# A change to a kernel

A Trainium2 kernel in raw Bass. Each change is traced through the code before it is run; then its result is given, and at the end why.

## The inputs

From the reference program:

~~~python
kernel_name = 'mk_seq_postln_d2_jaxref_r8_d3d2a6'
~~~

The reference program's inputs, by name, type and shape:

~~~text
L0_attn_x: float32 [2, 512, 512]
L0_attn_w_qkv: float32 [512, 768]
L0_attn_w_o: float32 [512, 512]
L0_ffn_bases: int8 [4, 512, 512]
L0_ffn_alphas: float32 [4, 512, 1]
L1_attn_in_proj_w: float32 [18560, 512]
L1_attn_conv_w: float32 [10240, 1, 4]
L1_attn_conv_b: float32 [10240]
L1_attn_dt_bias: float32 [128]
L1_attn_A_log: float32 [128]
L1_attn_D: float32 [128]
L1_attn_norm_w: float32 [8192]
L1_attn_out_w: float32 [512, 8192]
L1_ffn_base_W: float32 [512, 512]
L1_ffn_gate_W: float32 [28, 512]
L1_ffn_lora_A: float32 [28, 8, 512]
L1_ffn_lora_B: float32 [28, 512, 8]
~~~

## The kernel

This version passes the check below. Parts that the changes do not touch are left out, as marked.

~~~python
from contextlib import ExitStack
import numpy as np
import concourse.bass as bass
from concourse import mybir
F32 = mybir.dt.float32
F32R = mybir.dt.float32r
BF16 = mybir.dt.bfloat16
I8 = mybir.dt.int8
U32 = mybir.dt.uint32
ALU = mybir.AluOpType
ACT = mybir.ActivationFunctionType
AX_X = mybir.AxisListType.X
P = 128
SEQS, SEQ, DIM = 2, 512, 512
CHUNKS = SEQS * SEQ // P
# ... lines 16 to 24 left out
SSM_HEADS, HEAD_P, STATE, GROUPS, TAPS = 128, 64, 128, 8, 4
INNER = SSM_HEADS * HEAD_P
UNIT_HEADS = SSM_HEADS // GROUPS // 2
UNIT = UNIT_HEADS * HEAD_P
UT = UNIT // P
GROUP_W = INNER // GROUPS
STEPS = 2 * CHUNKS
# ... lines 32 to 39 left out
    def sb(self, name, shape, dt=F32, side=None):
        return self.ctx.enter_context(self.nc.sbuf_tensor(name, shape, dt, side=side))
    def ps(self, name, shape, dt=F32):
        return self.ctx.enter_context(self.nc.psum_tensor(name, shape, dt))
    def sem(self, name):
        return self.ctx.enter_context(self.nc.semaphore(name))
def wait(eng, sem, value):
    if not (isinstance(value, int) and value <= 0):
        eng.wait_ge(sem, value)
# ... lines 49 to 52 left out
def over(ap, n):
    p, a = ap.shape
    return ap.unsqueeze(2).to_broadcast([p, a, n])
# ... lines 56 to 60 left out
def attention(nc, d, keep):
    with ExitStack() as ctx:
# ... lines 63 to 105 left out
        k_done, exp_done, pv_done = n.sem("key_scores"), n.sem("exp_done"), n.sem("pv_done")
# ... lines 107 to 146 left out
        with nc.Block() as block:
            @block.sync
            def _(sp):
# ... lines 150 to 156 left out
                sp.dma_start(alphas[:].rearrange("p q o -> p (q o)"),
                             d["alphas"].to_broadcast([P, QUANT * DIM])).then_inc(in_q, 16)
# ... lines 159 to 162 left out
            def _(pe):
# ... lines 164 to 188 left out
                def for_maxima(b, par, u, it_next):
                    qc, heads = UNITS[u]
                    wide = (qc + 1) * P
                    for i, r in enumerate(heads):
                        if i == 2:
                            pe.wait_ge(rows_done, it_next + 1)
                        rows = slice(ROWS * (r % 2), ROWS * (r % 2) + ROWS)
# ... lines 196 to 202 left out
                def key_scores(it, par, r):
                    rows = slice(ROWS * (r % 2), ROWS * (r % 2) + ROWS)
                    if r % 2 == 0:
                        pe.wait_ge(*out_of(it, ("qm", r // 2)))
                    for u, unit in enumerate(k_units(r)):
                        wait(pe, exp_done, it * HEADS_K + r * 3 + u - 2)
# ... lines 209 to 214 left out
                def values(it, par, r):
                    pe.wait_ge(exp_done, it * HEADS_K + r * 3 + 3)
# ... lines 217 to 278 left out
            def _(act):
# ... lines 280 to 291 left out
                def body(it, par):
# ... lines 293 to 295 left out
                    def exps(r):
                        wait(act, pv_done, it * REP + r - 1)
                        for u, unit in enumerate(k_units(r)):
                            act.wait_ge(k_done, it * HEADS_K + r * 3 + u + 1)
                            wide = 2 * P if u == 2 else 4 * P
                            act.activation(probsT[:, r % 2, u * 512:u * 512 + wide], pK[:, u, 0:wide], ACT.Exp,
                                           scale=SCALE).then_inc(exp_done, 1)
# ... lines 303 to 311 left out
            def _(dve):
                dve.wait_ge(in_q, 32)
                done = 0
                for k in range(KT):
                    for q in range(QUANT):
# ... lines 317 to 319 left out
                        dve.tensor_tensor(dst, alphas[:, q], bases[:, k, q], ALU.mult).then_inc(weight, 1)
# ... lines 321 to 325 left out
                for k in range(KT):
                    dve.wait_ge(wo_high, k + 1)
                    dve.tensor_tensor(wo_parts[1][:, k], wo[:, k], wo_parts[0][:, k].bitcast(F32), ALU.subtract).then_inc(wo_low, 1)
# ... lines 329 to 342 left out
                def rows(it, par):
                    dve.wait_ge(*out_of(it, AHEAD[-1]))
                    high, low = qs[:, par, :, :, MAX_AT], qs[:, par, :, :, MAX_AT + 1]
                    dve.tensor_scalar(high, top[:], -1.0, None, ALU.mult).then_inc(max_high, 1)
                    dve.wait_ge(max_high, it + 2)
                    dve.scalar_tensor_tensor(low, top[:], -1.0, high.bitcast(F32), ALU.mult, ALU.subtract).then_inc(max_done, 1)
                def normalise(it):
# ... lines 350 to 357 left out
                    dve.tensor_tensor(dst.rearrange("p c (r e) -> p c r e", r=REP),
                                      o[:, :, 0:HD].rearrange("p (c r) e -> p c r e", r=REP),
                                      inv[:].rearrange("p (c r) -> p c r", r=REP).unsqueeze(3).to_broadcast([P, CPS, REP, HD]),
                                      ALU.mult).then_inc(norm_done, 1)
# ... lines 362 to 380 left out
            def _(pool):
# ... lines 382 to 397 left out
                def rotate(it, par):
# ... lines 399 to 405 left out
                    co = cos[:].unsqueeze(2).to_broadcast(shape)
                    si = sin[:].unsqueeze(2).to_broadcast(shape)
# ... lines 408 to 411 left out
                    for n_, (a, t) in enumerate(((even, co), (odd, si), (even, si), (odd, co))):
                        pool.tensor_tensor(prod[:, n_], a, t, ALU.mult).then_inc(rope, 1)
                    pool.wait_ge(rope, base + 4)
                    for at, (a, b, op) in enumerate(((0, 1, ALU.subtract), (2, 3, ALU.add))):
# ... lines 416 to 427 left out
                    pool.tensor_tensor(q_high, q_in.unsqueeze(2).to_broadcast([P, CPS * REP, 2, HD]),
                                       one[:].unsqueeze(1).to_broadcast([P, CPS * REP, 2, HD]), ALU.mult).then_inc(rope, 1)
                    pool.tensor_tensor(k_high, k_rot[:].unsqueeze(2).to_broadcast([P, CPS, 4, HD]),
                                       one[:, 0:1].unsqueeze(1).to_broadcast([P, CPS, 4, HD]), ALU.mult).then_inc(rope, 1)
# ... lines 432 to 434 left out
                    pool.tensor_tensor(q_low, q_in, q_high[:, :, 0].bitcast(F32), ALU.subtract).then_inc(rope, 1)
                    pool.tensor_tensor(k_low, k_rot[:].unsqueeze(2).to_broadcast([P, CPS, 2, HD]),
                                       k_high[:, :, 0:4:2].bitcast(F32), ALU.subtract).then_inc(rope, 1)
# ... lines 438 to 440 left out
                    pool.tensor_tensor(placed, src[:, :, (REP + 1) * HD:].unsqueeze(2).to_broadcast([P, CPS, REP, HD]),
                                       one[:, 0:1].unsqueeze(1).to_broadcast([P, CPS, REP, HD]), ALU.mult).then_inc(v_placed, 1)
                pool.wait_ge(in_tab, 32)
                bodies(pool, rotate)
class Plan:
    def __init__(self):
        self.first = [("x", j, 0) for j in range(UT)] + [("bc", 0, 0), ("bc", 0, 1), ("bc", 1, 0)]
        self.steps = []
        for k in range(STEPS):
            c, half = k % CHUNKS, k // CHUNKS
            ev = [] if half else [("cb", c)]
# ... lines 452 to 456 left out
        flat = [e for ev in self.steps for e in ev]
        self.fills = len(flat)
        self.convs = sum(e[0] != "cb" for e in flat)
    def events(self, g, k, last):
        fill = len(self.first) + self.fills * g + sum(len(e) for e in self.steps[:k])
        conv = len(self.first) + self.convs * g + sum(e[0] != "cb" for ev in self.steps[:k] for e in ev)
        out = []
        for e in self.steps[k]:
# ... lines 465 to 467 left out
            conv = conv + (e[0] != "cb")
        return out
    def emptied(self, g, k, i, sems):
        flat = [(kk, x) for kk, ev in enumerate(self.steps) for x in ev]
# ... lines 472 to 474 left out
        if p < 0:
            g, p = g - 1, p + len(flat)
        kk, event = flat[p]
        if event[0] == "cb":
            return sems["cb"], g * CHUNKS + event[1] + 1
# ... lines 480 to 483 left out
    def conv_parity(self, k, e):
        assert self.convs % 2 == 0
        at = [x for ev in self.steps[:k] for x in ev if x[0] != "cb"]
        return (len(self.first) + len(at) + [x for x in self.steps[k] if x[0] != "cb"].index(e)) % 2
    def ready(self, g, k, event):
# ... lines 489 to 491 left out
        if k < 0:
            count, k = count - self.convs, k + STEPS
        flat = [(kk, x) for kk, ev in enumerate(self.steps) for x in ev if x[0] != "cb"]
        return count + flat.index((k, event)) + 1
PLAN = Plan()
class Front:
    def __init__(self, nc, n):
# ... lines 499 to 507 left out
        self.cumB = n.sb("cum_all", [P, UNIT_HEADS, P])
        self.tab = n.sb("tables_in", [P, 3, CHUNKS, 2 * UNIT_HEADS])
        self.skip = n.sb("skip_in", [P, 2 * UNIT_HEADS])
# ... lines 511 to 513 left out
        self.in_staged, self.in_cum, self.in_tables = n.sem("in_staged"), n.sem("in_cum"), n.sem("in_tables")
# ... lines 515 to 522 left out
    def to_raw(self, sp, what, g, ahead, j):
        tile = slice(j * KT * P, (j + 1) * KT * P)
# ... lines 525 to 530 left out
    def group_tables(self, sp, tables, last, skips, g, ahead):
        first = (g + ahead) * 2 * UNIT_HEADS
        heads = slice(first, first + 2 * UNIT_HEADS) if isinstance(first, int) else bass.ds(first, 2 * UNIT_HEADS)
        for i in range(2):
            sp.dma_start(self.tab[:, i], tables[:, i, :, heads]).then_inc(self.in_tables, 16)
        sp.dma_start(self.tab[:, 2], last[:, :, heads].to_broadcast([P, CHUNKS, 2 * UNIT_HEADS])).then_inc(self.in_tables, 16)
        sp.dma_start(self.skip[:], indexed(skips, g, ahead).to_broadcast([P, 2 * UNIT_HEADS])).then_inc(self.in_tables, 16)
    def cums(self, sp, cum_rows, g, k, ahead=0):
        sp.dma_start(self.cumB[:].rearrange("p h t -> p (h t)"),
                     indexed(cum_rows[:, k // CHUNKS, k % CHUNKS], g, ahead).to_broadcast([P, UNIT_HEADS * P])
                     ).then_inc(self.in_cum, 16)
    def project(self, pe, event, bank, unit, group):
# ... lines 543 to 548 left out
        cols = slice(b * SEQ, (b + 1) * SEQ)
        split_product(pe, self.p_mix[:, bank], [lambda k, i=i: w[:, i, j, k] for i in range(2)],
                      [lambda k, x=x: x[:, k, cols] for x in (self.x_high, self.x_low)], KT).then_inc(self.mix_done, 1)
    def last_tap(self, act, event, fill, index, bank, par, half):
# ... lines 553 to 556 left out
        act.activation(self.conv[:, par], self.p_mix[:, bank], ACT.Identity, bias=w[:, TAPS:TAPS + 1],
                       scale=w[:, TAPS - 1:TAPS]).then_inc(self.tap_first, 1)
    def activate(self, act, event, index, par):
        kind, j, b = event
        cols = slice(b * SEQ, (b + 1) * SEQ)
# ... lines 562 to 564 left out
    def run_taps(self, dve, event, index, bank, par, half):
# ... lines 566 to 568 left out
        for back in range(1, TAPS):
            if back > 1:
                dve.wait_ge(self.taps, index * (TAPS - 1) + back - 1)
            m = dve.scalar_tensor_tensor(self.conv[:, par, back:], self.p_mix[:, bank, 0:SEQ - back],
                                         w[:, TAPS - 1 - back:TAPS - back], self.conv[:, par, back:],
                                         ALU.mult, ALU.add)
# ... lines 575 to 581 left out
    def x_low_part(self, pool, unit, j):
        pool.wait_ge(self.x_w_high, unit * UT + j + 1)
        pool.tensor_tensor(self.wx[:, 1, j], self.raw[:, j % 2], self.wx[:, 0, j].bitcast(F32),
                           ALU.subtract).then_inc(self.x_w_split, 1)
    def bc_low_part(self, pool, g, j):
        pool.wait_ge(self.bc_w_high, g * 2 + j + 1)
        pool.tensor_tensor(self.wbc[:, 1, j], self.raw[:, j], self.wbc[:, 0, j].bitcast(F32),
                           ALU.subtract).then_inc(self.bc_w_split, 1)
def layer0_tail(nc, d, keep):
    with ExitStack() as ctx:
# ... lines 592 to 627 left out
        def source(stage, c, k):
            if stage == 0:
                b, cc = divmod(c, CPS)
# ... lines 631 to 633 left out
        with nc.Block() as block:
            @block.sync
            def _(sp):
# ... lines 637 to 649 left out
                for u in range(2 * GROUPS):
                    sp.dma_start(keep["cum_dram"][u].rearrange("c h t -> h c t"),
                                 cum[u * UNIT_HEADS:(u + 1) * UNIT_HEADS, :].rearrange("h (c t) -> h c t", c=CHUNKS)
# ... lines 653 to 661 left out
            def _(pe):
# ... lines 663 to 696 left out
                for b in range(SEQS):
                    cols = slice(b * SEQ, (b + 1) * SEQ)
# ... lines 699 to 709 left out
            def _(act):
# ... lines 711 to 737 left out
                act.activation(dt[:], both, ACT.Identity, bias=head_small[:, 0:1]).then_inc(soft, 1)
# ... lines 739 to 741 left out
                act.activation(dabs[:], dabs[:], ACT.Exp, scale=-1.0).then_inc(soft, 1)
                act.wait_ge(soft, 3)
                act.activation(dabs[:], dabs[:], ACT.Ln, bias=1.0).then_inc(soft, 1)
                act.activation(head_small[:, 2:3], head_small[:, 1:2], ACT.Exp).then_inc(soft, 1)
# ... lines 746 to 755 left out
            def _(dve):
                dve.memset(neg_half[:], -0.5).then_inc(const2, 1)
                dve.memset(ones[:], 1.0).then_inc(const2, 1)
                def residual(i):
                    stage, c = divmod(i, CHUNKS)
# ... lines 761 to 770 left out
                def norm(i):
                    stage, c = divmod(i, CHUNKS)
                    dst = x0 if stage == 0 else acc
                    dve.wait_ge(rstd_done, i + 1)
                    dve.tensor_scalar(dst[:, c], dst[:, c], mv[:, i, 0:1], rstd[:, i:i + 1],
                                      ALU.subtract, ALU.mult).then_inc(norm_done, 1)
                def low_part(i):
# ... lines 778 to 784 left out
                    dve.tensor_tensor(low, pT[:, i % 2].rearrange("p (k t) -> p k t", k=KT), high.bitcast(F32),
                                      ALU.subtract).then_inc(flip_out, 1)
                low_part(0)
                for i in range(2 * CHUNKS):
# ... lines 789 to 798 left out
                    elif i == CHUNKS + 1:
                        dve.wait_ge(w_dt_high, 1)
                        dve.tensor_tensor(dt_low[:], w_dt[:], dt_high[:].bitcast(F32), ALU.subtract).then_inc(w_dt_low, 1)
# ... lines 802 to 814 left out
                dve.tensor_scalar(dabs[:], dt[:], head_small[:, 2:3], -1.0, ALU.mult, ALU.mult).then_inc(stats_done, 1)
                dve.wait_ge(stats_done, 4 * CHUNKS + 1)
                dve.wait_ge(const2, 2)
                for c in range(CHUNKS):
                    cols = slice(c * P, (c + 1) * P)
                    dve.tensor_tensor_scan(cum[:, cols], ones[:], dabs[:, cols], 0.0, ALU.mult, ALU.add).then_inc(scan, 1)
                for i in range(2, len(PLAN.first)):
                    channel(i)
            @block.gpsimd
            def _(pool):
                pool.wait_ge(const2, 2)
                for i in range(2 * CHUNKS):
                    if 2 <= i < 2 + KT:
                        k = i - 2
                        pool.wait_ge(w_lin_high, k + 1)
                        pool.tensor_tensor(w_parts[1][1][:, k], wq_t[:, k], w_parts[1][0][:, k].bitcast(F32),
                                           ALU.subtract).then_inc(w_lin_low, 1)
                    pool.wait_ge(var_done, i + 1)
                    pool.tensor_tensor(rstd[:, i:i + 1], ve[:, i:i + 1], neg_half[:], ALU.pow).then_inc(rstd_done, 1)
                    if 1 <= i <= UT:
                        front.x_low_part(pool, 0, i - 1)
                    elif UT < i <= UT + 2:
                        front.bc_low_part(pool, 0, i - 1 - UT)
def mixer(nc, d, keep):
    with ExitStack() as ctx:
        n = Named(nc, ctx)
        ident, acc, front = keep["ident"], keep["acc"], keep["front"]
        x_high, x_low, staged, small = front.x_high, front.x_low, front.staged, front.small
        X, BC, cumB, tab, skip, p_mix = front.X, front.BC, front.cumB, front.tab, front.skip, front.p_mix
        wg = n.sb("w_gate", [P, 2, KT, UNIT], F32R)
        wo = n.sb("w_out", [P, 2, UT, DIM], F32R)
        Btok = n.sb("b_tokens", [P, CHUNKS, STATE])
        cb = n.sb("cb", [P, CHUNKS, P])
        causal = n.sb("causal", [P, P])
# ... lines 849 to 854 stand in the diff
        state = n.sb("state", [P, UNIT_HEADS, HEAD_P])
        xtok = n.sb("x_tokens", [P, UNIT_HEADS, HEAD_P])
        xs = n.sb("x_to_state", [P, UNIT_HEADS, HEAD_P])
        xdt = n.sb("x_dt", [P, UNIT_HEADS, HEAD_P])
        xskip = n.sb("x_skip", [P, UNIT_HEADS, HEAD_P])
        sg = n.sb("silu_gate", [P, UNIT])
        y = n.sb("y", [P, 2, UNIT])
        ssq = n.sb("sum_squares", [P, 2, CHUNKS])
        mean_sq = n.sb("mean_square", [P, CHUNKS, 2])
        rms = n.sb("inv_rms", [P, CHUNKS])
        neg_half = n.sb("neg_half3", [P, 1])
        yT = n.sb("yT", [P, 2, UT, P], F32R)
        half_out = keep["attn"][:].rearrange("p c g n -> p (c g n)").rearrange("p (c n) -> p c n", c=CHUNKS)
        p_gate = n.ps("p_gate", [P, 512])
        p_out, p_intra, p_inter = n.ps("p_out", [P, 512]), n.ps("p_intra", [P, 512]), n.ps("p_inter", [P, 512])
        p_state, p_flip = n.ps("p_state", [P, 512]), n.ps("p_flip", [P, 512])
        in_staged, in_cum, in_tables, in_small = front.in_staged, front.in_cum, front.in_tables, front.in_small
        mix_done, taps, conv_done = front.mix_done, front.taps, front.conv_done
        const3 = n.sem("const3")
        gate_high, gate_split = n.sem("gate_high"), n.sem("gate_split")
# ... lines 875 to 881 stand in the diff
        cb_done = n.sem("cb_done")
        inter_done, carried_done = n.sem("inter_done"), n.sem("carried_done")
        st_done, state_steps, state_done = n.sem("st_done"), n.sem("state_steps"), n.sem("state_done")
        skip_sum = n.sem("skip_sum")
        intra_done, y_sum, y_done = n.sem("intra_done"), n.sem("y_sum"), n.sem("y_done")
        sq_done, ms_done, rms_done = n.sem("sq_done"), n.sem("ms_done"), n.sem("rms_done")
        out_done, out_free, both_done = n.sem("out_done"), n.sem("out_free"), n.sem("both_done")
        def carries(c):
            return c % CPS != 0
        def feeds(c):
            return c % CPS != CPS - 1
        PER_HALF = SEQS * (CPS - 1)
        def n_carries(g, k):
            return g * (2 * PER_HALF) + sum(carries(i % CHUNKS) for i in range(k))
        def n_feeds(g, k):
            return g * (2 * PER_HALF) + sum(feeds(i % CHUNKS) for i in range(k))
        def step(g, k):
            return g * STEPS + k
        def flip_index(g, k, back):
            s = step(g, k)
            if back:
                return 2 * s + (1 if isinstance(s, int) and s == GROUPS * STEPS - 1 else 2)
            return 0 if isinstance(s, int) and s == 0 else 2 * s - 1
        def groups(eng, body):
            body(0, True, False)
            with eng.Fori(1, GROUPS - 1) as g:
                body(g, False, False)
            body(GROUPS - 1, False, True)
        with nc.Block() as block:
            @block.sync
            def _(sp):
                def group(g, first, last):
                    for k in range(STEPS):
# ... lines 915 to 921 stand in the diff
                            front.to_stage(sp, d["w_out"][:, half], g, 0)
                        if k == 1 and not last:
                            sp.wait_ge(conv_done, PLAN.ready(g, 0, ("bc", 1, 1)))
                            front.load_bc_small(sp, d["bc_small"], g, 1)
                        if k == 2 and not last:
                            sp.wait_ge(group_done, g * 3 + 2)
                            front.group_tables(sp, keep["table_dram"], keep["last_dram"], d["skip"], g, 1)
                        if c == 2 and not (last and half):
                            sp.wait_ge(out_split, g * 2 + half + 1)
                            front.to_stage(sp, d["w_gate"][:, 1 - half], g, half)
                        if 2 <= c < 2 + UT and not (last and half):
                            unit = g * 2 + half + 1
                            if c < 4 and half:
                                sp.wait_ge(front.bc_w_split, g * 2 + 4)
                            else:
                                sp.wait_ge(front.x_w_split, unit * UT + max(c - 3, 0))
                            front.to_raw(sp, d["w_x"][:, 1 - half], g, half, c - 2)
                        if k == CHUNKS - 1 and not last:
                            sp.wait_ge(front.x_w_split, (g * 2 + 2) * UT)
                            for j in range(2):
                                front.to_raw(sp, d["w_bc"], g, 1, j)
                        if c == CPS + 1 and not last:
                            sp.wait_ge(conv_done, PLAN.ready(g, k - 2, ("x", UT - 1, 1)))
                            front.unit_small(sp, d["unit_small"][:, half], g, 1, half)
                groups(sp, group)
            @block.tensor
            def _(pe):
                freed = {"taps": taps, "cb": cb_done}
                def flip_x(g, k):
                    cols = slice(k % CHUNKS * P, (k % CHUNKS + 1) * P)
                    wait(pe, flip_out, flip_index(g, k, False))
# ... lines 953 to 955 left out
                def flip_y(g, k):
                    s = step(g, k)
# ... lines 958 to 962 left out
                def project_out(g, k):
                    s, half = step(g, k), k // CHUNKS
# ... lines 965 to 970 left out
                def group(g, first, last):
                    for k in range(STEPS):
                        half, c = divmod(k, CHUNKS)
                        s = step(g, k)
                        cols = slice(c * P, (c + 1) * P)
# ... lines 976 to 992 left out
                        if not (first and k == 0):
                            flip_y(g if k else g - 1, (k - 1) % STEPS)
                        if carries(c):
                            pe.wait_ge(state_done, n_feeds(g, k))
# ... lines 997 to 999 left out
                        for i, (e, fill, _) in enumerate(PLAN.events(g, k, last)):
                            if e[0] == "cb":
# ... lines 1002 to 1004 left out
                        if not (first and k == 0):
                            project_out(g if k else g - 1, (k - 1) % STEPS)
                        if feeds(c):
                            pe.wait_ge(xs_done, n_feeds(g, k) + 1)
                            if half == 0:
                                pe.wait_ge(cb_done, g * CHUNKS + c + 1)
                            wait(pe, state_done, n_feeds(g, k))
# ... lines 1012 to 1015 left out
                        pe.wait_ge(decay_done, s + 1)
                        pe.wait_ge(xdt_done, s + 1)
                        wait(pe, y_sum, s)
                        for h in range(UNIT_HEADS):
                            m = pe.matmul(p_intra[:, h * HEAD_P:(h + 1) * HEAD_P], decay[:, k % 2, h], xdt[:, h],
                                          start=True, stop=True)
                        m.then_inc(intra_done, 1)
                groups(pe, group)
                flip_y(GROUPS - 1, STEPS - 1)
                project_out(GROUPS - 1, STEPS - 1)
            @block.scalar
            def _(act):
                def gate_high_part(unit):
                    act.wait_ge(in_staged, unit * 32 + 16)
                    for k in range(KT):
                        act.activation(wg[:, 0, k], staged[:, k], ACT.Copy).then_inc(gate_high, 1)
                def out_high_part(unit, half):
                    act.wait_ge(in_staged, unit * 32 + 32)
                    for j in range(UT):
                        at_ = UT * (TAPS + 1) + j
                        act.activation(wo[:, 0, j], staged[:, j], ACT.Copy, scale=small[:, half, at_:at_ + 1]).then_inc(out_high, 1)
                gate_high_part(0)
                def empty_x(g, k):
                    act.wait_ge(flip_done, flip_index(g, k, False) + 1)
                    wait(act, xskip_done, step(g, k))
                    act.activation(xtok[:].rearrange("p h e -> p (h e)"), p_flip[:], ACT.Copy).then_inc(flip_out, 1)
                def empty_y(g, k):
                    s = step(g, k)
                    act.wait_ge(flip_done, flip_index(g, k, True) + 1)
                    wait(act, out_done, s)
                    act.activation(yT[:, 0].rearrange("p j t -> p (j t)"), p_flip[:], ACT.Copy).then_inc(y_high, 1)
                    act.activation(y[:, k % 2], y[:, k % 2], ACT.Square,
                                   accum_out=ssq[:, k // CHUNKS, k % CHUNKS:k % CHUNKS + 1]).then_inc(sq_done, 1)
# ... lines 1049 to 1065 stand in the diff
                        wait(act, y_done, s)
                        act.activation(sg[:], p_gate[:], ACT.Silu).then_inc(sg_done, 1)
                        before = (g if k else g - 1, (k - 1) % STEPS)
                        if not (first and k == 0):
                            empty_y(*before)
                        if c == CHUNKS - 1 and not (last and half):
                            gate_high_part(g * 2 + half + 1)
                        target = 1 - half if c >= CPS else half
                        convs = [(i, e) for i, e in enumerate(PLAN.events(g, k, last)) if e[0][0] != "cb"]
                        for i, (e, fill, index) in convs:
                            if e[0] == "x" and c == CPS:
                                act.wait_ge(in_small[target], (g + half) * 16 + 16)
                            if e == ("bc", 0, 0):
                                act.wait_ge(front.in_bc, g * 16 + 32)
                            front.last_tap(act, e, fill, index, PLAN.parity(k, i), PLAN.conv_parity(k, e), target)
                        for i, (e, fill, index) in convs:
                            front.activate(act, e, index, PLAN.conv_parity(k, e))
                        if not (first and k == 0) and before[1] < CHUNKS:
# ... lines 1084 to 1089 stand in the diff
                groups(act, group)
                empty_y(GROUPS - 1, STEPS - 1)
            @block.vector
            def _(dve):
                dve.memset(neg_half[:], -0.5).then_inc(const3, 1)
                def out_low_part(unit, half):
                    for j in range(UT):
                        at_ = UT * (TAPS + 1) + j
                        dve.wait_ge(out_high, unit * UT + j + 1)
                        m = dve.scalar_tensor_tensor(wo[:, 1, j], staged[:, j], small[:, half, at_:at_ + 1],
                                                     wo[:, 0, j].bitcast(F32), ALU.mult, ALU.subtract)
# ... lines 1101 to 1122 stand in the diff
                                      yT[:, 0].rearrange("p j t -> p (j t)").bitcast(F32), ALU.subtract).then_inc(flip_out, 1)
                def mean_square(g, k):
                    c = k % CHUNKS
                    at_ = g * CHUNKS + c
                    dve.wait_ge(sq_done, step(g, k) + 1)
                    dve.tensor_scalar(mean_sq[:, c, 0:1], ssq[:, 0, c:c + 1], ssq[:, 1, c:c + 1], 1.0 / GROUP_W,
                                      ALU.add, ALU.mult).then_inc(ms_done, 1)
                    dve.wait_ge(ms_done, at_ * 2 + 1)
                    dve.tensor_scalar(mean_sq[:, c, 1:2], mean_sq[:, c, 0:1], EPS, None, ALU.add).then_inc(ms_done, 1)
                def out_sum(g, k):
                    c = k % CHUNKS
                    at_ = g * CHUNKS + c
                    dve.wait_ge(out_done, step(g, k) + 1)
                    dve.wait_ge(rms_done, at_ + 1)
                    dve.scalar_tensor_tensor(acc[:, c], p_out[:], rms[:, c:c + 1], acc[:, c],
                                             ALU.mult, ALU.add).then_inc(out_free, 1)
                    dve.wait_ge(out_free, step(g, k) + 1)
# ... lines 1140 to 1146 stand in the diff
                    for k in range(STEPS):
                        half, c = divmod(k, CHUNKS)
                        s = step(g, k)
# ... lines 1150 to 1158 stand in the diff
                            dve.tensor_tensor(dtend[:], dtg[:], exps[:, 1], ALU.mult).then_inc(group_done, 1)
                        events = PLAN.events(g, k, last)
                        if half == 0:
                            bank = PLAN.parity(k, 0)
                            dve.wait_ge(mix_done, events[0][1] + 1)
                            dve.tensor_copy(Btok[:, c], p_mix[:, bank, 0:P])
                            dve.tensor_tensor(cb[:, c], p_mix[:, bank, P:2 * P], causal[:], ALU.mult).then_inc(cb_done, 1)
# ... lines 1166 to 1171 stand in the diff
                            wait(dve, sq_done, s - 1)
                            carried = y[:, k % 2].rearrange("p (h e) -> p h e", h=UNIT_HEADS)
                            dve.tensor_tensor(carried, p_inter[:].rearrange("p (h e) -> p h e", h=UNIT_HEADS),
                                              over(exps[:, 0, c, mine], HEAD_P), ALU.mult).then_inc(carried_done, 1)
                            dve.wait_ge(carried_done, nc_ + 1)
                            dve.wait_ge(xskip_done, s + 1)
                            dve.tensor_tensor(xskip[:], xskip[:], carried, ALU.add).then_inc(skip_sum, 1)
                        else:
                            dve.wait_ge(xskip_done, s + 1)
                        if not (first and k == 0) and before[1] >= CHUNKS:
                            mean_square(*before)
                        for i, (e, fill, index) in enumerate(events):
                            if e[0] != "cb":
                                front.run_taps(dve, e, index, PLAN.parity(k, i), PLAN.conv_parity(k, e), 1 - half if c >= CPS else half)
                        if not (first and k == 0) and before[1] >= CHUNKS:
                            out_sum(*before)
                        if 3 <= c < 3 + UT and not (last and half):
                            front.x_high_part(dve, g * 5 + 4 + 3 * half + (c - 3) // 2, c - 3)
                        if k == CHUNKS and not last:
                            for j in range(2):
                                front.bc_high_part(dve, g * 5 + 6, j)
                        if feeds(c):
                            nf = n_feeds(g, k)
                            flat = state[:].rearrange("p h e -> p (h e)")
                            dve.wait_ge(st_done, nf + 1)
                            if carries(c):
                                dve.tensor_tensor(state[:], state[:], over(exps[:, 2, c, mine], HEAD_P),
                                                  ALU.mult).then_inc(state_steps, 1)
                                per = SEQS * (CPS - 2)
                                before_ = sum(feeds(i % CHUNKS) and carries(i % CHUNKS) for i in range(k))
                                dve.wait_ge(state_steps, g * (2 * per) + before_ + 1)
                                dve.tensor_tensor(flat, p_state[:], flat, ALU.add).then_inc(state_done, 1)
                            else:
                                dve.tensor_copy(flat, p_state[:]).then_inc(state_done, 1)
                        dve.wait_ge(intra_done, s + 1)
# ... lines 1207 to 1214 left out
                        dve.tensor_tensor(yk, yk, sg[:], ALU.mult).then_inc(y_done, 1)
# ... lines 1216 to 1218 left out
                y_low_part(GROUPS - 1, STEPS - 1)
                mean_square(GROUPS - 1, STEPS - 1)
                out_sum(GROUPS - 1, STEPS - 1)
            @block.gpsimd
            def _(pool):
                pool.memset(causal[:], 1.0).then_inc(const3, 1)
                pool.wait_ge(const3, 2)
                pool.affine_select(out=causal[:], in_=causal[:], compare_op=ALU.is_ge, fill=0.0, base=0,
                                   pattern=[[1, P]], channel_multiplier=-1).then_inc(const3, 1)
                def gate_low_part(unit):
                    for k in range(KT):
                        pool.wait_ge(gate_high, unit * KT + k + 1)
                        m = pool.tensor_tensor(wg[:, 1, k], staged[:, k], wg[:, 0, k].bitcast(F32), ALU.subtract)
                    m.then_inc(gate_split, 1)
                gate_low_part(0)
                def inverse_rms(g, k):
                    c = k % CHUNKS
                    pool.wait_ge(ms_done, (g * CHUNKS + c) * 2 + 2)
                    pool.tensor_tensor(rms[:, c:c + 1], mean_sq[:, c, 1:2], neg_half[:], ALU.pow).then_inc(rms_done, 1)
                def group(g, first, last):
                    for k in range(STEPS):
                        half, c = divmod(k, CHUNKS)
                        s = step(g, k)
                        mine = slice(half * UNIT_HEADS, (half + 1) * UNIT_HEADS)
                        if k == 0:
                            pool.wait_ge(group_done, g * 3 + 3)
                        pool.wait_ge(flip_out, flip_index(g, k, False) + 1)
                        if feeds(c):
                            wait(pool, st_done, n_feeds(g, k))
                            pool.tensor_tensor(xs[:], xtok[:], over(dtend[:, c, mine], HEAD_P),
                                               ALU.mult).then_inc(xs_done, 1)
                        wait(pool, intra_done, s)
                        pool.tensor_tensor(xdt[:], xtok[:], over(dtg[:, c, mine], HEAD_P),
                                           ALU.mult).then_inc(xdt_done, 1)
# ... lines 1253 to 1264 stand in the diff
                        if 3 <= c < 3 + UT and not (last and half):
                            front.x_low_part(pool, g * 2 + half + 1, c - 3)
                        if k == CHUNKS and not last:
                            for j in range(2):
                                front.bc_low_part(pool, g + 1, j)
                        if c == CHUNKS - 1 and not (last and half):
                            pool.wait_ge(gate_done, s + 1)
                            gate_low_part(g * 2 + half + 1)
                groups(pool, group)
                inverse_rms(GROUPS - 1, STEPS - 1)
def experts(nc, d, keep, out):
    with ExitStack() as ctx:
        n = Named(nc, ctx)
        ident, x3 = keep["ident"], keep["acc"]
        w = n.sb("w_experts", [P, KT, DIM + SIDE])
        w_high = n.sb("w_experts_high", [P, KT, DIM + SIDE], F32R)
        w_low = n.sb("w_experts_low", [P, KT, DIM + SIDE], F32R)
        wb = n.sb("w_lora_b", [P, 2, DIM])
        iota = n.sb("iota", [P, EXPERTS])
        neg_half = n.sb("neg_half4", [P, 1])
        stats = n.sb("ln4_stats", [P, 2, nc.vector.BN_STATS_DIM])
        mv = n.sb("ln4_mv", [P, 2 * CHUNKS, 2])
        ve = n.sb("ln4_ve", [P, 2 * CHUNKS])
        rstd = n.sb("ln4_rstd", [P, 2 * CHUNKS])
        xT = n.sb("x3T", [P, 2, 2, KT, P], F32R)
        side = n.sb("side", [P, 2, SIDE])
        top = n.sb("top8", [P, 2, 8])
        top_at = n.sb("top8_at", [P, 2, 8], U32)
        pick = n.sb("pick", [P, 2, 8])
        gates = n.sb("gates", [P, 2, 2, EXPERTS])
        h = n.sb("h", [P, 2, LORA])
# ... lines 1296 to 1312 left out
        with nc.Block() as block:
# ... lines 1314 to 1324 left out
            def _(pool):
# ... lines 1326 to 1329 left out
                for i in range(2 * CHUNKS):
                    pool.wait_ge(var_done, i + 1)
                    pool.tensor_tensor(rstd[:, i:i + 1], ve[:, i:i + 1], neg_half[:], ALU.pow).then_inc(rstd_done, 1)
                    if i in (3, 5):
                        k = 2 if i == 3 else 3
                        pool.wait_ge(w4_high, k + 1)
                        pool.tensor_tensor(w_low[:, k], w[:, k], w_high[:, k].bitcast(F32), ALU.subtract).then_inc(w4_low_pool, 1)
# ... lines 1337 to 1377 left out
            def _(act):
# ... lines 1379 to 1386 left out
                def exponential(c):
                    act.wait_ge(pick_steps, PICK * c + 4)
                    act.activation(pick[:, c % 2, 3:4], pick[:, c % 2, 2:3], ACT.Exp).then_inc(gap_exp, 1)
# ... lines 1390 to 1409 left out
            def _(dve):
# ... lines 1411 to 1416 left out
                def norm(i, dst, sem):
                    dve.wait_ge(rstd_done, i + 1)
                    dve.tensor_scalar(dst, dst, mv[:, i, 0:1], rstd[:, i:i + 1], ALU.subtract, ALU.mult).then_inc(sem, 1)
                def low(c):
                    dve.wait_ge(high4, c + 1)
                    dve.tensor_tensor(xT[:, c % 2, 1], pT[:, c % 2].rearrange("p (k t) -> p k t", k=KT),
                                      xT[:, c % 2, 0].bitcast(F32), ALU.subtract).then_inc(flip_out, 1)
                dve.wait_ge(const4, 2)
                for c in range(CHUNKS):
# ... lines 1426 to 1428 left out
                    if c in (4, 6):
                        k = 0 if c == 4 else 1
                        dve.wait_ge(w4_high, k + 1)
                        dve.tensor_tensor(w_low[:, k], w[:, k], w_high[:, k].bitcast(F32), ALU.subtract).then_inc(w4_low, 1)
# ... lines 1433 to 1435 left out
                def choose(c):
# ... lines 1437 to 1446 left out
                    then(dve.tensor_tensor(p[:, 2:3], top[:, par, 1:2], top[:, par, 0:1], ALU.subtract), 4)
# ... lines 1448 to 1452 left out
                    then(dve.tensor_tensor(p[:, 6:7], p[:, 5:6], p[:, 3:4], ALU.mult), 7)
                    dve.tensor_scalar(gates[:, par, 0], iota[:], p[:, 0:1], p[:, 5:6], ALU.is_equal, ALU.mult).then_inc(pick_steps, 1)
                    then(dve.tensor_scalar(gates[:, par, 1], iota[:], p[:, 1:2], p[:, 6:7], ALU.is_equal, ALU.mult), 9)
                    dve.scalar_tensor_tensor(gates[:, par, 0], gates[:, par, 0], 1.0, gates[:, par, 1],
                                             ALU.mult, ALU.add).then_inc(gate_sum, 1)
                    dve.wait_ge(gate_sum, c + 1)
                    wait(dve, hflip, c - 1)
                    dve.scalar_tensor_tensor(h[:, par].rearrange("p (e r) -> p e r", r=RANK),
                                             side[:, par, EXPERTS:].rearrange("p (e r) -> p e r", r=RANK), LORA_SCALE,
                                             over(gates[:, par, 0], RANK), ALU.mult, ALU.mult).then_inc(h_done, 1)
# ... lines 1463 to 1475 left out
def build(nc, d, out):
    cum_rows = nc.dram_tensor("cum_rows", [GROUPS, 2, CHUNKS, UNIT_HEADS * P], F32, kind="Internal").ap()
# ... lines 1478 to 1501 left out
def laid_out(x):
# ... lines 1503 to 1522 left out
    return {
# ... lines 1524 to 1536 left out
        "skip": f(np.asarray(x["L1_attn_D"]).reshape(GROUPS, 2 * UNIT_HEADS)),
# ... lines 1538 to 1552 left out
~~~

## The check

Each version is built for the chip and then run in the instruction-level simulator with its race detector on. The run must end, and the outputs must be finite and agree with the reference within bounds. A version can fail by a data race, a semaphore race, a deadlock, NaN or inf, wrong values, a read of memory that it has not written, or a refusal by the build. The simulator fills memory that was never written with NaN and refuses most reads of bytes that still belong to an earlier tile. The race detector takes semaphore waits and drains, with what follows from them, as order. Queue order serves between TensorE's matmuls and transposes, except in the row-tile case below; on another engine it does not order a compute instruction's write after an earlier compute instruction's read, whatever the distance. It also counts as data races, when nothing orders them, two engines on one PSUM bank and 32-partition quadrant, reads included; two matmuls from different row tiles of one tiling mode into one bank and quadrant; and two Pool instructions in which different Q7 cores both read or both write the same 16 partitions, the cores being counted from each operand's start partition. A wait on an engine's compute instruction covers its earlier compute instructions. Most reads of SBUF or PSUM bytes last written under another tensor's name are refused, padding included.

## Change 1, to the kernel above

~~~diff
--- before.py
+++ after.py
@@ -849,6 +849,7 @@
         decay = keep["wq_t"][:].rearrange("p k n -> p (k n)").rearrange("p (a h t) -> p a h t", a=2, h=UNIT_HEADS)
         logs = n.sb("group_logs", [P, 3, CHUNKS, 2 * UNIT_HEADS])
         exps = n.sb("group_exps", [P, 3, CHUNKS, 2 * UNIT_HEADS])
+        neg = n.sb("minus_cum", [P, CHUNKS, 2 * UNIT_HEADS])
         dtg = n.sb("group_dt", [P, CHUNKS, 2 * UNIT_HEADS])
         dtend = n.sb("group_dt_end", [P, CHUNKS, 2 * UNIT_HEADS])
         dg = n.sb("group_skip", [P, 2 * UNIT_HEADS])
@@ -875,7 +876,7 @@
         out_high, out_split = n.sem("out_high"), n.sem("out_split")
         y_high = n.sem("y_high")
         logs_done, exps_done, group_done = n.sem("logs_steps"), n.sem("exps_done"), n.sem("group_ready")
-        arg_done, exp_done, decay_done = n.sem("arg_done"), n.sem("decay_exp_done"), n.sem("decay_done")
+        exp_done, decay_done = n.sem("decay_exp_done"), n.sem("decay_done")
         flip_done, flip_out = n.sem("flip_done"), n.sem("flip_emptied")
         xs_done, xdt_done, xskip_done = n.sem("xs_done"), n.sem("xdt_done"), n.sem("xskip_done")
         gate_done, sg_done = n.sem("gate_done"), n.sem("sg_done")
@@ -915,7 +916,7 @@
                         half, c = divmod(k, CHUNKS)
                         s = step(g, k)
                         if k + 1 < STEPS or not last:
-                            sp.wait_ge(arg_done, s + 1)
+                            sp.wait_ge(exp_done, s + 1)
                             front.cums(sp, keep["cum_rows"], g, (k + 1) % STEPS, (k + 1) // STEPS)
                         if c == 0:
                             sp.wait_ge(gate_split, g * 2 + half + 1)
@@ -1049,17 +1050,24 @@
                 def keep_half(g, k):
                     act.wait_ge(out_done, step(g, k) + 1)
                     act.activation(half_out[:, k % CHUNKS], p_out[:], ACT.Copy).then_inc(out_free, 1)
+                def exponentials(s, k):
+                    half, c = divmod(k, CHUNKS)
+                    act.wait_ge(in_cum, s * 16 + 16)
+                    wait(act, intra_done, s - 1)
+                    for h in range(UNIT_HEADS):
+                        head = half * UNIT_HEADS + h
+                        m = act.activation(decay[:, k % 2, h], cumB[:, h], ACT.Exp, bias=neg[:, c, head:head + 1])
+                    m.then_inc(exp_done, 1)
+                act.wait_ge(logs_done, 4)
+                exponentials(0, 0)
                 def group(g, first, last):
-                    act.wait_ge(logs_done, g * 3 + 3)
+                    act.wait_ge(logs_done, g * 4 + 4)
                     wait(act, y_sum, step(g, 0))
                     act.activation(exps[:].rearrange("p a c h -> p (a c h)"), logs[:].rearrange("p a c h -> p (a c h)"),
                                    ACT.Exp).then_inc(exps_done, 1)
                     for k in range(STEPS):
                         half, c = divmod(k, CHUNKS)
                         s = step(g, k)
-                        act.wait_ge(arg_done, s + 1)
-                        flat = decay[:, k % 2].rearrange("p h t -> p (h t)")
-                        act.activation(flat, flat, ACT.Exp).then_inc(exp_done, 1)
                         if c % CPS == 0:
                             empty_x(g, k)
                         act.wait_ge(gate_done, s + 1)
@@ -1084,6 +1092,10 @@
                             keep_half(*before)
                         if (k + 1) % CPS:
                             empty_x(g, k + 1)
+                        if k == STEPS - 1 and not last:
+                            act.wait_ge(logs_done, g * 4 + 8)
+                        if k + 1 < STEPS or not last:
+                            exponentials(s + 1, (k + 1) % STEPS)
                         if c == 0:
                             wait(act, out_done, s)
                             out_high_part(g * 2 + half, half)
@@ -1101,22 +1113,21 @@
                     m.then_inc(out_split, 1)
                 def decay_logs(g):
                     dve.wait_ge(in_tables, g * 64 + 64)
+                    wait(dve, exp_done, step(g, 0))
                     dve.tensor_copy(logs[:, 0], tab[:, 0]).then_inc(logs_done, 1)
+                    dve.tensor_scalar(neg[:], tab[:, 0], -1.0, None, ALU.mult).then_inc(logs_done, 1)
                     dve.tensor_copy(logs[:, 2], tab[:, 2]).then_inc(logs_done, 1)
                     dve.tensor_tensor(logs[:, 1], tab[:, 2], tab[:, 0], ALU.subtract).then_inc(logs_done, 1)
-                def arguments(s, k):
+                decay_logs(0)
+                dve.wait_ge(const3, 3)
+                def decay_product(g, k):
                     half, c = divmod(k, CHUNKS)
-                    dve.wait_ge(in_cum, s * 16 + 16)
-                    wait(dve, intra_done, s - 1)
-                    for h in range(UNIT_HEADS):
-                        head = half * UNIT_HEADS + h
-                        m = dve.tensor_scalar(decay[:, k % 2, h], cumB[:, h], logs[:, 0, c, head:head + 1], 0.0,
-                                              ALU.subtract, ALU.min)
-                    m.then_inc(arg_done, 1)
-                decay_logs(0)
-                dve.wait_ge(logs_done, 3)
-                arguments(0, 0)
-                dve.wait_ge(const3, 3)
+                    dve.wait_ge(exp_done, step(g, k) + 1)
+                    if half == 0:
+                        dve.wait_ge(cb_done, g * CHUNKS + c + 1)
+                    dve.scalar_tensor_tensor(decay[:, k % 2], decay[:, k % 2], 1.0,
+                                             cb[:, c].unsqueeze(1).to_broadcast([P, UNIT_HEADS, P]),
+                                             ALU.min, ALU.mult).then_inc(decay_done, 1)
                 def y_low_part(g, k):
                     dve.wait_ge(y_high, step(g, k) + 1)
                     dve.tensor_tensor(yT[:, 1].rearrange("p j t -> p (j t)"), p_flip[:],
@@ -1140,7 +1151,8 @@
                     dve.scalar_tensor_tensor(acc[:, c], half_out[:, c], rms[:, c:c + 1], acc[:, c],
                                              ALU.mult, ALU.add).then_inc(both_done, 1)
                 def group(g, first, last):
-                    wait(dve, decay_done, step(g, 0))
+                    wait(dve, xs_done, n_feeds(g, 0))
+                    wait(dve, xdt_done, step(g, 0))
                     wait(dve, xskip_done, step(g, 0))
                     dve.tensor_copy(dtg[:], tab[:, 1]).then_inc(group_done, 1)
                     dve.tensor_copy(dg[:], skip[:]).then_inc(group_done, 1)
@@ -1150,9 +1162,6 @@
                         mine = slice(half * UNIT_HEADS, (half + 1) * UNIT_HEADS)
                         if k == STEPS - 1 and not last:
                             decay_logs(g + 1)
-                            dve.wait_ge(logs_done, g * 3 + 6)
-                        if k + 1 < STEPS or not last:
-                            arguments(s + 1, (k + 1) % STEPS)
                         if k == 0:
                             dve.wait_ge(exps_done, g + 1)
                             dve.wait_ge(group_done, g * 3 + 1)
@@ -1166,6 +1175,7 @@
                         before = (g if k else g - 1, (k - 1) % STEPS)
                         if not (first and k == 0):
                             y_low_part(*before)
+                        decay_product(g, k)
                         if carries(c):
                             nc_ = n_carries(g, k)
                             dve.wait_ge(inter_done, nc_ + 1)
@@ -1253,12 +1263,6 @@
                         wait(pool, y_sum, s)
                         pool.tensor_tensor(xskip[:], xtok[:], over(dg[:, mine], HEAD_P),
                                            ALU.mult).then_inc(xskip_done, 1)
-                        pool.wait_ge(exp_done, s + 1)
-                        if half == 0:
-                            pool.wait_ge(cb_done, g * CHUNKS + c + 1)
-                        pool.tensor_tensor(decay[:, k % 2], decay[:, k % 2],
-                                           cb[:, c].unsqueeze(1).to_broadcast([P, UNIT_HEADS, P]),
-                                           ALU.mult).then_inc(decay_done, 1)
                         before = (g if k else g - 1, (k - 1) % STEPS)
                         if not (first and k == 0) and before[1] >= CHUNKS:
                             inverse_rms(*before)
~~~

### Trace

1. The diff, in order.
   - New SBUF tensor `neg`, [128, 8, 16] fp32, 512 bytes per partition.
   - Semaphore `arg_done` goes.
   - SP gates `front.cums` on `exp_done` instead of `arg_done`.
   - ScalarE gains `exponentials(s, k)`: cumB to `decay[:, k % 2, h]`, with bias `neg`. The `logs_done` thresholds move from 3 to 4 per group, and the old in-place Exp goes.
   - VectorE: `decay_logs` gains a wait and the `neg` write. `arguments` goes, and `decay_product` (min, then times cb) comes in.
   - The VectorE group start waits on `xs_done` and `xdt_done` instead of `decay_done`.
   - Pool loses its decay multiply with the waits on `exp_done` and `cb_done`.

2. Counts of `logs_done`. `decay_logs` now increments four times: logs 0, neg, logs 2, logs 1. Group g is complete at 4g+4. ScalarE waits 4 before `exponentials(0, 0)`, `g * 4 + 4` before the group Exp, and `g * 4 + 8` at k=15. For g=0 that last value is 8, which `decay_logs(1)` reaches; for g=6 it is 32. The last group skips it. All increments come from VectorE, so no other producer can meet these waits.

3. Does anything overwrite `neg` while ScalarE still reads it? `wait(dve, exp_done, step(g, 0))` for `decay_logs(1)` means 16, so steps 0 to 15 have finished their exponentials. `exp_done` rises on the last head only, but a wait on an engine's compute instruction covers its earlier compute instructions. The same wait lies after the group's Exp of `logs`. The first read of `neg` follows `logs_done` 4, so its bytes are written under that name.

4. Is `tab` reloaded under the new read? SP's `group_tables` waits `group_done` at g*3+2. Those increments are VectorE copies issued after `decay_logs(g)`, so the new `neg` read is covered.

5. cumB. For step 0, ScalarE waits `in_cum` 16. SP waits `exp_done` 1, then loads step 1, and ScalarE waits 32. In a middle trip s=20, ScalarE waits 336 and SP refills after `exp_done` 21. At g=7, k=15 SP loads nothing and ScalarE skips the next call. Loads and reads alternate strictly.

6. The two decay slots. `exponentials(s, k)` waits `intra_done` at s-1, so the matmuls of steps 0 to s-2 are done. Step 2 writes slot 0 after `intra_done` 1, meaning step 0 has been read. The earlier VectorE write of that slot is ordered as well, since the matmuls waited for `decay_done`. `decay_product` waits `exp_done` s+1, and TensorE waits `decay_done` s+1. Each link is a semaphore.

7. `cb` now has VectorE as both reader and writer, and queue order does not protect a later write from an earlier read there. At g=1, c=0 the write follows the read at g=0, k=8. Between them VectorE executes `dve.wait_ge(intra_done, s + 1)` with s=8; TensorE produced that after `decay_done` 9. The chain closes the write-after-read. For read-after-write, half 0 waits `cb_done` g*8+c+1; half 1 comes later and is covered by a higher count already awaited.

8. What went with the old `decay_done` wait at the group start? It covered Pool's reads of dtg, dtend and dg. Now `xs_done` n_feeds(g,0)=12g, `xdt_done` 16g and the kept `xskip_done` 16g cover them: xs and xdt are the readers of dtend and dtg, xskip of dg. Pool's own writes keep their waits: `st_done` for xs, `intra_done` for xdt, `y_sum` for xskip. `xtok` is refilled only after `xskip_done`, which follows xs and xdt on Pool. `inverse_rms` keeps `ms_done`.

9. Is there a cycle? ScalarE's end of step k needs cumB for k+1, which SP issues first in its step k after the exponentials of step k; those were issued at the end of ScalarE's step k-1. At k=0 the exponentials of step 1 precede `out_high_part`, and they need only `exp_done` 1 and the load. SP reaches `out_split` at k=2 afterwards. VectorE at k waits for exponentials from ScalarE's k-1, whose convolutions and flips need VectorE work of k-1 only.

   At k=15, VectorE's `decay_logs` waits `exp_done` 16(g+1), from ScalarE's end of k=14. That needs `xskip_done` of step 14 and `intra_done` through step 13, both earlier. ScalarE then waits `logs_done` at its own end of k=15, with VectorE's part early in its k=15. SP's wait on `x_w_split` +1 at k=4 depends on Pool's c=3 work. TensorE lines 976 to 992 are left out, so its exact flip placement is not visible, but the diff does not alter them. No cycle is found.

10. Legality. `neg[:, c, head:head+1]` is a [128,1] bias, which the Trainium skill's ScalarE page allows as a per-partition pointer. `decay_product` has two SBUF inputs on 128 partitions and an immediate 1.0; the in-place output matches shape [128, 8, 128]. No Pool or PSUM operand is added. The 512 bytes are small; the total cannot be formed.

11. Does the clamp after Exp change the values? For t ≥ s the argument cum[t] − cum[s] is not positive and min leaves it. For t < s the argument is positive, up to the decay summed over a chunk. Above about 88 the Exp becomes inf. `ALU.min` with 1.0 gives 1, and the causal cb is 0 there, so the product is 0 and no inf times 0 is formed. Diagonal entries remain 1. The input magnitudes are not printed, so whether inf occurs in `decay` is open; no output can carry it, because min comes first.

12. Weighing. Ordering, counts and values close. The riskiest new access is VectorE's read of `cb` against its rewrite in the next group, closed by `dve.wait_ge(intra_done, s + 1)`. The remaining doubt is a transient inf from the unclamped Exp, should intermediate infinities count; the stated demand is finite outputs. The forecast is a pass, with that inf as the likeliest failure.

Verdict before the run: it passes the check (chance of passing: 66 in 100).

### Result

The version produced NaN or inf.

~~~text
NonfiniteError: dt.float32@cum_all_set:[[1024, 128], [1, 128]]_acted has 1869 nonfinite elements, 11.407470703125%
~~~

## Trying a fix

Steps 11 and 12 name this fault as the likeliest failure. The [128, 128] operand is one head of `cumB` (`cum_all`) under the unclamped Exp: 1869 of 16384 results, 11.407 percent, are nonfinite, and the check refuses them before the later `ALU.min`. The clamp must precede Exp.

~~~diff
--- before.py
+++ after.py
@@ -850,5 +850,4 @@
         logs = n.sb("group_logs", [P, 3, CHUNKS, 2 * UNIT_HEADS])
         exps = n.sb("group_exps", [P, 3, CHUNKS, 2 * UNIT_HEADS])
-        neg = n.sb("minus_cum", [P, CHUNKS, 2 * UNIT_HEADS])
         dtg = n.sb("group_dt", [P, CHUNKS, 2 * UNIT_HEADS])
         dtend = n.sb("group_dt_end", [P, CHUNKS, 2 * UNIT_HEADS])
@@ -877,5 +876,5 @@
         y_high = n.sem("y_high")
         logs_done, exps_done, group_done = n.sem("logs_steps"), n.sem("exps_done"), n.sem("group_ready")
-        exp_done, decay_done = n.sem("decay_exp_done"), n.sem("decay_done")
+        arg_done, exp_done, decay_done = n.sem("arg_done"), n.sem("decay_exp_done"), n.sem("decay_done")
         flip_done, flip_out = n.sem("flip_done"), n.sem("flip_emptied")
         xs_done, xdt_done, xskip_done = n.sem("xs_done"), n.sem("xdt_done"), n.sem("xskip_done")
@@ -1057,10 +1056,14 @@
                     for h in range(UNIT_HEADS):
                         head = half * UNIT_HEADS + h
-                        m = act.activation(decay[:, k % 2, h], cumB[:, h], ACT.Exp, bias=neg[:, c, head:head + 1])
-                    m.then_inc(exp_done, 1)
-                act.wait_ge(logs_done, 4)
+                        m = act.activation(decay[:, k % 2, h], cumB[:, h], ACT.Relu, scale=-1.0,
+                                           bias=logs[:, 0, c, head:head + 1])
+                    m.then_inc(arg_done, 1)
+                    act.wait_ge(arg_done, s + 1)
+                    flat = decay[:, k % 2].rearrange("p h t -> p (h t)")
+                    act.activation(flat, flat, ACT.Exp, scale=-1.0).then_inc(exp_done, 1)
+                act.wait_ge(logs_done, 3)
                 exponentials(0, 0)
                 def group(g, first, last):
-                    act.wait_ge(logs_done, g * 4 + 4)
+                    act.wait_ge(logs_done, g * 3 + 3)
                     wait(act, y_sum, step(g, 0))
                     act.activation(exps[:].rearrange("p a c h -> p (a c h)"), logs[:].rearrange("p a c h -> p (a c h)"),
@@ -1094,5 +1097,5 @@
                             empty_x(g, k + 1)
                         if k == STEPS - 1 and not last:
-                            act.wait_ge(logs_done, g * 4 + 8)
+                            act.wait_ge(logs_done, g * 3 + 6)
                         if k + 1 < STEPS or not last:
                             exponentials(s + 1, (k + 1) % STEPS)
@@ -1116,5 +1119,4 @@
                     wait(dve, exp_done, step(g, 0))
                     dve.tensor_copy(logs[:, 0], tab[:, 0]).then_inc(logs_done, 1)
-                    dve.tensor_scalar(neg[:], tab[:, 0], -1.0, None, ALU.mult).then_inc(logs_done, 1)
                     dve.tensor_copy(logs[:, 2], tab[:, 2]).then_inc(logs_done, 1)
                     dve.tensor_tensor(logs[:, 1], tab[:, 2], tab[:, 0], ALU.subtract).then_inc(logs_done, 1)
~~~

Relu of cum[s] - cum[t] is the negated clamped argument, so Exp with scale -1.0 stays at or below about 1. `arg_done` s+1 orders the in-place Exp after all Relu writes, and `exp_done` still covers both. `neg` has no reader left, so `logs_done` returns to three per group, giving 3, g*3+3 and g*3+6. Remaining risks are Relu with a pointer bias in the simulator and a second fault that the early stop hid. Chance of passing: 84 in 100.

The patched version passed the check.

The run confirms that clamping before Exp removes the nonfinite result; the patched version was not run on a chip. The cause cites "Steps 11 and 12", but only step 12 ranks the inf as likeliest; step 11 leaves it open. The patch cures the fault and gives up `neg` and the one biased Exp per head, but keeps the moves to ScalarE and VectorE. `ALU.min` with 1.0 stays, now nearly redundant. SP could reload `cumB` on `arg_done`, since Relu is its last reader.

## Why change 1 failed

The deciding rule comes from the message: the simulator tests an activation's own result, so a nonfinite value fails even where the next instruction would remove it. Before the change, `ALU.subtract, ALU.min` with 0.0 in `arguments` kept every argument of Exp at or below 0, masked entries included.

On a chip likely only the checker objects: if VectorE's min of inf and 1 is 1, the causal `cb` of 0 makes the product 0. This was not run.

The trace in hindsight. Step 11 described the overflow correctly, then discounted it: "no output can carry it, because min comes first." Step 12 leaned the same way with "the stated demand is finite outputs". It did name that inf as the likeliest failure, yet it still forecast a pass, although the failure list named "NaN or inf" without limiting it to outputs.

The removed `arguments` showed the purpose of its clamp. The input magnitudes are not printed, so the number of nonfinite elements could not be predicted, but no printed line bounded the argument, and that should have ranked a failure by NaN or inf above a pass.

The counts in step 2 and the order of the decay slots in step 6 hold; the patched version returns `logs_done` to three per group and rests on the same `intra_done` wait.

To carry over. When a change moves a clamp from before an Exp to after it, bound the Exp's own argument over every element, masked ones included, since this simulator refuses a nonfinite activation result even if the next instruction would remove it.
